# A raw-semaphore kernel for cross attention and a sparse top-4 mixture of experts, with on-chip routing, an entry ring and indirect gather/add

A Trainium2 kernel in raw Bass, reviewed for correctness before it was run.

## The reference

~~~python
import numpy as np
import jax
import jax.numpy as jnp
def _softmax(x, axis=-1):
    return jax.nn.softmax(x, axis=axis)
def _gelu(x):
    return jax.nn.gelu(x, approximate=True)
def _silu(x):
    return jax.nn.silu(x)
def _sigmoid(x):
    return jax.nn.sigmoid(x)
def _layernorm(x, axis=-1, eps=1e-05):
    m = jnp.mean(x, axis=axis, keepdims=True)
    v = jnp.var(x, axis=axis, keepdims=True)
    return (x - m) / jnp.sqrt(v + eps)
def _scatter_add(tgt, idx, src, axis=0):
    return tgt.at[idx].add(src)
def _segment_sum(src, seg, n):
    return jax.ops.segment_sum(src, seg, n)
kernel_name = 'mk_xattn_ffn_d1_seqx_r8_bac557'
def setup_inputs(seed: int=0):
    np.random.seed(seed)
    _w = jnp.asarray
    def _rec_inputs():
        import jax
        import jax.numpy as jnp
        _rk = jax.random.key(seed)
        x = -7.109e-05 + 0.9999 * jax.random.normal(jax.random.fold_in(_rk, 1), (16, 56, 512), jnp.float32)
        _lenS = 56 - jax.random.randint(jax.random.fold_in(_rk, 7), (16,), 0, max(1, 56 // 4) + 1, jnp.int32)
        _lenS2 = 1500 - jax.random.randint(jax.random.fold_in(_rk, 8), (16,), 0, max(1, 1500 // 4) + 1, jnp.int32)
        _ctx_4096P = jax.random.normal(jax.random.fold_in(_rk, 11), (16, 16, 512), jnp.float32)
        _ctx_4096c = jax.random.dirichlet(jax.random.fold_in(_rk, 511), 0.3 * jnp.ones((16,), jnp.float32), (16, 1500))
        _ctx_4096t = jnp.einsum('bsk,bkd->bsd', _ctx_4096c, _ctx_4096P)
        _ctx_4096t = _ctx_4096t * jax.lax.rsqrt(jnp.mean(jnp.square(_ctx_4096t)) + 1e-12) * 0.953939
        ctx_4096 = -2.6191e-05 + 0.999952 * (_ctx_4096t + 0.3 * jax.random.normal(jax.random.fold_in(_rk, 611), (16, 1500, 512), jnp.float32))
        return (x, ctx_4096)
    x, ctx_4096 = _rec_inputs()
    def _L0_xattn_setup():
        import jax, jax.numpy as jnp
        import numpy as np
        TEXT_DIM = 512
        FEATURE_DIM = 512
        def _xavier_uniform(key, shape):
            fan_in, fan_out = (shape[1], shape[0])
            limit = float(np.sqrt(6.0 / (fan_in + fan_out)))
            return jax.random.uniform(key, shape, jnp.float32, -limit, limit)
        key = jax.random.key(seed)
        k1, k2, k3, k4 = jax.random.split(key, 4)
        text = jax.random.normal(k1, (8, 256, TEXT_DIM), jnp.float32)
        features = jax.random.normal(k2, (8, 72, FEATURE_DIM), jnp.float32)
        Wq = _xavier_uniform(k3, (FEATURE_DIM, TEXT_DIM))
        bq = jnp.zeros((FEATURE_DIM,), jnp.float32)
        Wk = _xavier_uniform(k4, (FEATURE_DIM, FEATURE_DIM))
        bk = jnp.zeros((FEATURE_DIM,), jnp.float32)
        return {'text': text, 'features': features, 'Wq': Wq, 'bq': bq, 'Wk': Wk, 'bk': bk}
    _L0_xattn_all = _L0_xattn_setup()
    _L0_xattn_in = {k: v for k, v in _L0_xattn_all.items() if k in ('Wq', 'bq', 'Wk', 'bk')}
    del _L0_xattn_all
    def _L0_ffn_setup():
        import jax, jax.numpy as jnp
        import numpy as np
        H = 512
        I = 256
        E = 16
        TOPK = 4
        SI = 256
        key = jax.random.key(seed)
        ks = jax.random.split(key, 9)
        s = 0.02
        return {'hidden_states': jax.random.normal(ks[0], (2, 256, H), dtype=jnp.float32), 'gate_w': jax.random.normal(ks[1], (E, H), dtype=jnp.float32) * s, 'bias': jnp.zeros((E,), dtype=jnp.float32), 'Wg': jax.random.normal(ks[2], (E, I, H), dtype=jnp.float32) * s, 'Wu': jax.random.normal(ks[3], (E, I, H), dtype=jnp.float32) * s, 'Wd': jax.random.normal(ks[4], (E, H, I), dtype=jnp.float32) * s, 'Sg': jax.random.normal(ks[5], (SI, H), dtype=jnp.float32) * s, 'Su': jax.random.normal(ks[6], (SI, H), dtype=jnp.float32) * s, 'Sd': jax.random.normal(ks[7], (H, SI), dtype=jnp.float32) * s}
    _L0_ffn_all = _L0_ffn_setup()
    _L0_ffn_in = {k: v for k, v in _L0_ffn_all.items() if k in ('gate_w', 'bias', 'Wg', 'Wu', 'Wd', 'Sg', 'Su', 'Sd')}
    del _L0_ffn_all
    return {'x': x, 'ctx_4096': ctx_4096, 'L0_xattn_Wq': _L0_xattn_in['Wq'], 'L0_xattn_bq': _L0_xattn_in['bq'], 'L0_xattn_Wk': _L0_xattn_in['Wk'], 'L0_xattn_bk': _L0_xattn_in['bk'], 'L0_ffn_gate_w': _L0_ffn_in['gate_w'], 'L0_ffn_bias': _L0_ffn_in['bias'], 'L0_ffn_Wg': _L0_ffn_in['Wg'], 'L0_ffn_Wu': _L0_ffn_in['Wu'], 'L0_ffn_Wd': _L0_ffn_in['Wd'], 'L0_ffn_Sg': _L0_ffn_in['Sg'], 'L0_ffn_Su': _L0_ffn_in['Su'], 'L0_ffn_Sd': _L0_ffn_in['Sd']}
def reference(x, ctx_4096, L0_xattn_Wq, L0_xattn_bq, L0_xattn_Wk, L0_xattn_bk, L0_ffn_gate_w, L0_ffn_bias, L0_ffn_Wg, L0_ffn_Wu, L0_ffn_Wd, L0_ffn_Sg, L0_ffn_Su, L0_ffn_Sd):
    import jax
    import jax.numpy as jnp
    def _L0_xattn_ref(text, features, Wq, bq, Wk, bk):
        import jax, jax.numpy as jnp
        import numpy as np
        TEXT_DIM = 512
        FEATURE_DIM = 512
        def _xavier_uniform(key, shape):
            fan_in, fan_out = (shape[1], shape[0])
            limit = float(np.sqrt(6.0 / (fan_in + fan_out)))
            return jax.random.uniform(key, shape, jnp.float32, -limit, limit)
        Q = jnp.einsum('btx,dx->btd', text, Wq) + bq
        K = jnp.einsum('bpx,dx->bpd', features, Wk) + bk
        scale = 1.0 / jnp.sqrt(jnp.asarray(K.shape[-1], K.dtype))
        scores = jnp.einsum('btd,bpd->btp', Q, K) * scale
        attn = jax.nn.softmax(scores, axis=-1)
        attended = jnp.einsum('btp,bpd->btd', attn, features)
        return attended
    def _L0_ffn_ref(hidden_states, gate_w, bias, Wg, Wu, Wd, Sg, Su, Sd):
        import jax, jax.numpy as jnp
        import numpy as np
        H = 512
        I = 256
        E = 16
        TOPK = 4
        SI = 256
        orig_shape = hidden_states.shape
        x = hidden_states.reshape(-1, orig_shape[-1])
        scores = jax.nn.sigmoid(x @ gate_w.T) + bias
        topk_w, topk_idx = jax.lax.top_k(scores, TOPK)
        topk_w = topk_w / (jnp.sum(topk_w, axis=-1, keepdims=True) + 1e-20)
        cw = jnp.sum(jax.nn.one_hot(topk_idx, E, dtype=x.dtype) * topk_w[..., None], axis=1)
        g = jnp.einsum('th,eih->eti', x, Wg)
        u = jnp.einsum('th,eih->eti', x, Wu)
        z = jax.nn.silu(g) * u
        zw = z * cw.T[:, :, None]
        out = jnp.einsum('eti,ehi->th', zw, Wd)
        out = out + jax.nn.silu(x @ Sg.T) * (x @ Su.T) @ Sd.T
        return out.reshape(orig_shape)
    x = x + _L0_xattn_ref(_layernorm(x, axis=-1), ctx_4096, L0_xattn_Wq, L0_xattn_bq, L0_xattn_Wk, L0_xattn_bk)
    x = x + _L0_ffn_ref(_layernorm(x, axis=-1), L0_ffn_gate_w, L0_ffn_bias, L0_ffn_Wg, L0_ffn_Wu, L0_ffn_Wd, L0_ffn_Sg, L0_ffn_Su, L0_ffn_Sd)
    return x
_drawn_inputs = setup_inputs
def setup_inputs(seed=0):
    import zlib
    import numpy as np
    out = dict(_drawn_inputs(seed))
    spreads = {'L0_xattn_bq': (0.0, 0.467), 'L0_xattn_bk': (0.0, 0.8), 'L0_ffn_bias': (0.0, 0.599)}
    factors = {'L0_ffn_gate_w': 4.863, 'L0_ffn_Wg': 3.751, 'L0_ffn_Wu': 3.692, 'L0_ffn_Wd': 3.67}
    for name, (base, spread) in spreads.items():
        noise = np.random.default_rng([zlib.crc32(name.encode()), seed]).standard_normal(out[name].shape)
        drawn = base * np.exp(spread * noise) if base else spread * noise
        out[name] = jnp.asarray(drawn.astype(out[name].dtype))
    for name, factor in factors.items():
        out[name] = (out[name] * factor).astype(out[name].dtype)
    return out
~~~

## The kernel

A first version; none has passed the check yet.

The kernel processes the 16 sequences as eight pairs. It keeps attention, normalisation, the gate and the shared expert software-pipelined over five engines, and ordering comes only from counted semaphores. During the pair loop it ranks each token per expert and scatters (token, weight) entries into 1024-row expert regions in DRAM. It then computes a plan of active experts and their 128-row tiles. In a second phase it streams expert weights through two slots and entry tiles through an eight-slot ring, gathers the normalised rows, runs the expert, scales by the routing weight and adds the rows into the output.

~~~python
import concourse.bass as bass
from concourse import mybir
from contextlib import ExitStack
import numpy as np
BATCH, TEXT, DIM = 16, 56, 512
CTX = 1500
EXPERTS, INNER, TOPK = 16, 256, 4
P = 128
KD = DIM // P
KI = INNER // P
PAIRS = BATCH // 2
HALF = P // 2
PAIR_TOKENS = 2 * TEXT
TOKENS = BATCH * TEXT
ROW_TILE = 125
ROW_TILES = CTX // ROW_TILE
GROUPS = 3
PER_GROUP = ROW_TILES // GROUPS
CHUNKS = 3
CHUNK = CTX // CHUNKS
SPRAY = 112
SCALE = float(DIM) ** -0.5
EPS = 1e-5
REGION = 1024
TILES_MAX = -(-TOKENS // P)
DUMP = EXPERTS * REGION
RING = 8
WFREE = KD * 2 * INNER + KI * DIM
C_ID, C_TRI, C_IOTA, C_REGION = 0, P, 2 * P, 2 * P + EXPERTS
C_VALID = C_REGION + EXPERTS
C_DUMP = C_VALID + 1
C_TOK = C_DUMP + TOPK
C_THR = C_TOK + 1
C_ALL = C_THR + TILES_MAX
class Chain:
    def __init__(self, eng, sem):
        self.eng, self.sem, self.base, self.n = eng, sem, 0, 0
    def mark(self, ins):
        ins.then_inc(self.sem, 1)
        self.n += 1
    def link(self, ins):
        self.mark(ins)
        self.eng.wait_ge(self.sem, self.base + self.n)
    def body(self, start, i, per):
        self.base, self.n = start + i * per, 0
    def now(self):
        return self.base + self.n
def moe_attention_kernel(nc, x, ctx, ctx_t, wq_t, bq, wk, bk, gate_t, gate_b, experts, shared,
                         consts, entry_init, out):
    fp32, bf16 = mybir.dt.float32, mybir.dt.bfloat16
    i32, u32 = mybir.dt.int32, mybir.dt.uint32
    ALU, ACT, AX = mybir.AluOpType, mybir.ActivationFunctionType, mybir.AxisListType
    h_rows = nc.dram_tensor("h_rows", [TOKENS + P, DIM], fp32, kind="Internal").ap()
    entries = nc.dram_tensor("entries", [DUMP + PAIRS * TOPK * P, 2], i32, kind="Internal").ap()
    x_v = x.rearrange("(r b) t d -> b t r d", b=2)
    nat_v = ctx.rearrange("(r b) (p g c) d -> r g p b (c d)", b=2, g=GROUPS, c=PER_GROUP)
    es = ExitStack()
    with es:
        def sb(name, shape, dt=fp32):
            return es.enter_context(nc.sbuf_tensor(name, shape, dt))
        def sem(name):
            return es.enter_context(nc.semaphore(name))
        ctx_cols = sb("ctx_cols", [P, KD * 2 * CTX])
        ctx_rows = sb("ctx_rows", [P, GROUPS, 2, PER_GROUP * DIM])
        xs = sb("xs", [P, PAIRS, DIM])
        wq_sb = sb("wq_sb", [P, KD, DIM])
        wk_sb = sb("wk_sb", [P, KD, DIM])
        shared_sb = sb("shared_sb", [P, WFREE])
        gate_sb = sb("gate_sb", [P, KD, EXPERTS])
        gate_bias = sb("gate_bias", [P, EXPERTS])
        bq_sb = sb("bq_sb", [P, KD])
        bk_sb = sb("bk_sb", [P, KD])
        cst = sb("cst", [P, C_ALL])
        tri = sb("tri", [P, P], bf16)
        ones = sb("ones", [P, P], bf16)
        ones_row = sb("ones_row", [1, EXPERTS])
        zero_rows = sb("zero_rows", [P, DIM])
        neg_half = sb("neg_half", [P, 1])
        xn = sb("xn", [P, DIM])
        xn_t = sb("xn_t", [P, KD, P])
        q_t = sb("q_t", [P, KD, P])
        g_t = sb("g_t", [P, KD, P])
        probs = sb("probs", [P, CTX])
        probs_t = sb("probs_t", [P, ROW_TILES * P])
        h = sb("h", [P, DIM])
        h_t = sb("h_t", [P, KD, P])
        acc = sb("acc", [P, DIM])
        expo = sb("expo", [P, KI, P])
        expo1 = sb("expo1", [P, KI, P])
        recip = sb("recip", [P, KI, P])
        gated = sb("gated", [P, KI, P])
        z = sb("z", [P, KI, P])
        stats = sb("stats", [P, 6])
        mean_var = sb("mean_var", [P, 2])
        var_eps = sb("var_eps", [P, 1])
        rstd = sb("rstd", [P, 1])
        row_max = sb("row_max", [P, 1])
        max_c = sb("max_c", [P, 1])
        exp_bias = sb("exp_bias", [P, 1])
        row_sum = sb("row_sum", [P, 1])
        row_inv = sb("row_inv", [P, 1])
        c_sb = sb("c_sb", [P, 1])
        g_exp = sb("g_exp", [P, EXPERTS])
        g_exp1 = sb("g_exp1", [P, EXPERTS])
        g_sig = sb("g_sig", [P, EXPERTS])
        g_score = sb("g_score", [P, EXPERTS])
        top = sb("top", [P, 8])
        top_i = sb("top_i", [P, 8], u32)
        top_f = sb("top_f", [P, TOPK])
        w_sum = sb("w_sum", [P, 1])
        w_inv = sb("w_inv", [P, 1])
        onehot = sb("onehot", [P, TOPK, EXPERTS])
        picked = sb("picked", [P, EXPERTS])
        mask = sb("mask", [P, EXPERTS], bf16)
        base = sb("base", [P, EXPERTS])
        rank = sb("rank", [P, EXPERTS])
        rank_sel = sb("rank_sel", [P, TOPK, EXPERTS])
        place_f = sb("place_f", [P, TOPK])
        place = sb("place", [P, TOPK], i32)
        dump_at = sb("dump_at", [P, TOPK])
        token = sb("token", [P, 1])
        entry = sb("entry", [P, TOPK, 2], i32)
        cnt = sb("cnt", [1, EXPERTS])
        above = sb("above", [1, EXPERTS, TILES_MAX])
        n_tiles = sb("n_tiles", [1, EXPERTS])
        active = sb("active", [1, EXPERTS])
        incl = sb("incl", [1, EXPERTS])
        excl = sb("excl", [1, EXPERTS])
        turn = sb("turn", [1, EXPERTS, EXPERTS])
        turn_on = sb("turn_on", [1, EXPERTS, EXPERTS])
        turn_n = sb("turn_n", [1, EXPERTS, EXPERTS])
        turn_e = sb("turn_e", [1, EXPERTS, EXPERTS])
        plan_f = sb("plan_f", [1, 2 * EXPERTS + 2])
        plan = sb("plan", [1, 2 * EXPERTS + 2], i32)
        ring = sb("ring", [P, RING, 2], i32)
        take_at = sb("take_at", [P, 1], i32)
        add_at = sb("add_at", [P, 1], i32)
        taken = sb("taken", [P, DIM])
        taken_t = sb("taken_t", [P, KD, P])
        y_sb = sb("y_sb", [P, DIM])
        ident = cst[:, C_ID:C_ID + P]
        iota16 = cst[:, C_IOTA:C_IOTA + EXPERTS]
        region = cst[:, C_REGION:C_REGION + EXPERTS]
        valid = cst[:, C_VALID:C_VALID + 1]
        scores = es.enter_context(nc.psum_tensor("scores", [P, CHUNKS, 512], fp32))
        b3, b4, b5, b6, b7 = (es.enter_context(nc.psum_tensor(n, [P, 512], fp32))
                              for n in ("b3", "b4", "b5", "b6", "b7"))
        x_loaded, c_loaded = sem("x_loaded"), sem("c_loaded")
        wq_loaded, wk_loaded, sh_loaded = sem("wq_loaded"), sem("wk_loaded"), sem("sh_loaded")
        cols_loaded = [sem(f"cols_loaded{k}") for k in range(KD)]
        rows_loaded = [sem(f"rows_loaded{g}") for g in range(GROUPS)]
        cols_used, rows_used = sem("cols_used"), sem("rows_used")
        init_ready, init_stored = sem("init_ready"), sem("init_stored")
        var_ready, rstd_ready, xn_ready = sem("var_ready"), sem("rstd_ready"), sem("xn_ready")
        xt_ready, xnt_ready = sem("xt_ready"), sem("xnt_ready")
        q_ready, qt_ready, g_ready, gt_ready, c_read = (sem("q_ready"), sem("qt_ready"), sem("g_ready"),
                                                       sem("gt_ready"), sem("c_read"))
        scores_ready, bias_ready, probs_ready = sem("scores_ready"), sem("bias_ready"), sem("probs_ready")
        pt_ready, ptt_ready, attended_ready = sem("pt_ready"), sem("ptt_ready"), sem("attended_ready")
        x1_ready, h_ready, ht_ready, htt_ready = sem("x1_ready"), sem("h_ready"), sem("ht_ready"), sem("htt_ready")
        gate_ready, gexp_ready, mask_ready = sem("gate_ready"), sem("gexp_ready"), sem("mask_ready")
        rank_ready, rank_read, entries_ready = sem("rank_ready"), sem("rank_read"), sem("entries_ready")
        entries_stored, h_stored, acc_stored = sem("entries_stored"), sem("h_stored"), sem("acc_stored")
        up_ready, expo_ready, z_ready, y_ready, acc_ready = (sem("up_ready"), sem("expo_ready"), sem("z_ready"),
                                                             sem("y_ready"), sem("acc_ready"))
        plan_ready, entry_loaded, entry_free = sem("plan_ready"), sem("entry_loaded"), sem("entry_free")
        expert_loaded = [sem(f"expert_loaded{i}") for i in range(2)]
        expert_used = [sem(f"expert_used{i}") for i in range(2)]
        gathered, taken_used, tt_ready = sem("gathered"), sem("taken_used"), sem("tt_ready")
        ysb_ready, added = sem("ysb_ready"), sem("added")
        waited = sem("waited")
        dve_step, pool_step = sem("dve_step"), sem("pool_step")
        block = es.enter_context(nc.Block())
        def settle(eng):
            eng.sem_inc(waited, 1)
        expert_w = [ctx_cols[:, i * WFREE:(i + 1) * WFREE] for i in range(2)]
        @block.sync
        def _(sp):
            sp.dma_start(cst[:], consts).then_inc(c_loaded, 16)
            for b in range(2):
                sp.dma_start(xs[HALF * b:HALF * b + TEXT, :, :], x_v[b]).then_inc(x_loaded, 16)
            for b in range(2):
                sp.dma_start(xs[HALF * b + TEXT:HALF * (b + 1), :, :], entry_init[1]).then_inc(x_loaded, 16)
            sp.dma_start(wq_sb[:], wq_t).then_inc(wq_loaded, 16)
            sp.dma_start(bq_sb[:], bq).then_inc(wq_loaded, 16)
            sp.dma_start(wk_sb[:], wk).then_inc(wk_loaded, 16)
            sp.dma_start(bk_sb[:], bk).then_inc(wk_loaded, 16)
            def load_cols(r, k):
                sp.dma_start(ctx_cols[:, k * 2 * CTX:(k + 1) * 2 * CTX],
                             ctx_t[bass.ds(r, 1), k, :, :].rearrange("a p n -> (a p) n")).then_inc(cols_loaded[k], 16)
            def load_rows(r, g):
                v = nat_v[bass.ds(r, 1), g, :, :, :].rearrange("a p b n -> (a p) b n")
                sp.dma_start(ctx_rows[0:SPRAY, g, :, :], v[0:SPRAY]).then_inc(rows_loaded[g], 16)
                sp.dma_start(ctx_rows[SPRAY:ROW_TILE, g, :, :], v[SPRAY:ROW_TILE]).then_inc(rows_loaded[g], 16)
            for k in range(KD):
                load_cols(0, k)
            for g in range(GROUPS):
                load_rows(0, g)
            sp.dma_start(gate_sb[:], gate_t).then_inc(sh_loaded, 16)
            sp.dma_start(gate_bias[:], gate_b.to_broadcast([P, EXPERTS])).then_inc(sh_loaded, 16)
            sp.dma_start(shared_sb[:], shared).then_inc(sh_loaded, 16)
            sp.dma_start(entries[0:DUMP, :].rearrange("(p n) c -> p (n c)", p=P), entry_init[0]).then_inc(init_stored, 16)
            sp.wait_ge(init_ready, 1)
            sp.dma_start(h_rows[TOKENS:TOKENS + P, :], zero_rows[:]).then_inc(init_stored, 16)
            sp.dma_start(out[TOKENS:TOKENS + P, :], zero_rows[:]).then_inc(init_stored, 16)
            with sp.Fori(0, PAIRS - 1) as r:
                for k in range(KD):
                    sp.wait_ge(cols_used, r * KD + (k + 1))
                    load_cols(r + 1, k)
                for g in range(GROUPS):
                    sp.wait_ge(rows_used, r * GROUPS + (g + 1))
                    load_rows(r + 1, g)
            sp.wait_ge(cols_used, KD * PAIRS)
            sp.wait_ge(plan_ready, 1)
            sp.wait_ge(entries_stored, PAIRS * TOPK * 16)
            t = sp.alloc_register("sp_tile")
            sp.reg_mov(t, 0)
            with sp.Fori(0, EXPERTS // 2) as turn2:
                for s in range(2):
                    n = sp.value_load(plan[0:1, bass.ds(turn2 * 2 + s, 1)], min_val=0, max_val=TILES_MAX)
                    e = sp.value_load(plan[0:1, bass.ds(turn2 * 2 + (EXPERTS + s), 1)], min_val=0, max_val=EXPERTS - 1)
                    with sp.If(n > 0):
                        sp.wait_ge(expert_used[s], turn2)
                        sp.dma_start(expert_w[s], experts[bass.ds(e, 1), :, :].rearrange("a p n -> (a p) n")
                                     ).then_inc(expert_loaded[s], 16)
                        settle(sp)
                        with sp.Fori(0, n) as j:
                            tv = sp.snap(t, min_val=0, max_val=EXPERTS * TILES_MAX)
                            free, loaded = sp.snap(tv + 1), sp.snap(tv * 16)
                            slot, at = sp.snap(tv % RING), sp.snap((e * (REGION // P) + j) * P)
                            sp.wait_ge(entry_free, free)
                            sp.wait_ge(entry_loaded, loaded)
                            settle(sp)
                            sp.dma_start(ring[:, bass.ds(slot, 1), :].rearrange("p a c -> p (a c)"),
                                         entries[bass.ds(at, P), :]
                                         ).then_inc(entry_loaded, 16)
                            sp.reg_add(t, t, 1)
        @block.gpsimd
        def _(pool):
            nc.gpsimd.memset(neg_half[:], -0.5).then_inc(pool_step, 1)
            nc.gpsimd.memset(zero_rows[:], 0.0).then_inc(init_ready, 1)
            for _ in range(RING):
                nc.gpsimd.memset(ones_row[:], 1.0).then_inc(entry_free, 1)
            pool.wait_ge(pool_step, 1)
            def power(i):
                pool.wait_ge(var_ready, i + 1)
                nc.gpsimd.tensor_tensor(rstd[:], var_eps[:], neg_half[:], ALU.pow).then_inc(rstd_ready, 1)
            def scatter(r):
                pool.wait_ge(entries_ready, r + 1)
                settle(pool)
                for k in range(TOPK):
                    nc.gpsimd.indirect_dma_start(
                        entries[:, :], bass.IndirectOffsetOnAxis(ap=place[:, k:k + 1], axis=0),
                        entry[:, k, :], None).then_inc(entries_stored, 16)
            power(0)
            power(1)
            pool.wait_ge(init_stored, 48)
            with pool.Fori(1, PAIRS - 1) as p:
                power(p * 2)
                power(p * 2 + 1)
                scatter(p - 1)
            power(2 * PAIRS - 2)
            scatter(PAIRS - 2)
            power(2 * PAIRS - 1)
            scatter(PAIRS - 1)
            pool.wait_ge(plan_ready, 1)
            lead = pool.value_load(plan[0:1, 2 * EXPERTS + 1:2 * EXPERTS + 2], min_val=TOKENS * TOPK // P - 2,
                                   max_val=TOKENS * TOPK // P + EXPERTS)
            pool.wait_ge(h_stored, PAIRS * 32)
            pool.wait_ge(acc_stored, PAIRS * 32)
            def gather(t):
                pool.wait_ge(entry_loaded, (t + 1) * 16)
                nc.gpsimd.tensor_copy(take_at[:], ring[:, bass.ds(t % RING, 1), 0]).then_inc(pool_step, 1)
            def gather_start(t):
                pool.wait_ge(taken_used, t)
                settle(pool)
                nc.gpsimd.indirect_dma_start(taken[:], None, h_rows[:, :],
                                             bass.IndirectOffsetOnAxis(ap=take_at[:, 0:1], axis=0)
                                             ).then_inc(gathered, 16)
            def add(t):
                pool.wait_ge(ysb_ready, t + 1)
                pool.wait_ge(added, t * 16)
                settle(pool)
                nc.gpsimd.indirect_dma_start(out[:, :], bass.IndirectOffsetOnAxis(ap=add_at[:, 0:1], axis=0),
                                             y_sb[:], None, compute_op=ALU.add).then_inc(added, 16)
            def add_index(t):
                nc.gpsimd.tensor_copy(add_at[:], ring[:, bass.ds(t % RING, 1), 0]).then_inc(entry_free, 1)
            def take(t):
                pool.wait_ge(gathered, t * 16)
                gather(t)
                pool.wait_ge(pool_step, t + 2)
                gather_start(t)
            def give(t):
                pool.wait_ge(added, t * 16)
                add_index(t)
                pool.wait_ge(entry_free, t + (RING + 1))
                add(t)
            take(0)
            take(1)
            with pool.Fori(0, lead) as t:
                take(t + 2)
                give(t)
            pool.wait_ge(gathered, (lead + 2) * 16)
            gather_start(lead + 2)
            give(lead)
            give(lead + 1)
            pool.wait_ge(added, (lead + 2) * 16)
            pool.wait_ge(gathered, (lead + 3) * 16)
        @block.tensor
        def _(pe):
            def transposes(bank, src):
                for k in range(KD):
                    last = nc.tensor.transpose(bank[:, k * P:(k + 1) * P], src[:, k * P:(k + 1) * P], ident)
                return last
            def x_transpose(p, bank):
                pe.wait_ge(xn_ready, p + 1)
                transposes(bank, xn).then_inc(xt_ready, 1)
            def project(p):
                pe.wait_ge(xnt_ready, p + 1)
                for m in range(KD):
                    for k in range(KD):
                        last = nc.tensor.matmul(b6[:, m * P:(m + 1) * P], wq_sb[:, k, m * P:(m + 1) * P],
                                                xn_t[:, k, :], start=(k == 0), stop=(k == KD - 1))
                last.then_inc(q_ready, 1)
                pe.wait_ge(qt_ready, p + 1)
                for m in range(KD):
                    for k in range(KD):
                        last = nc.tensor.matmul(b7[:, m * P:(m + 1) * P], wk_sb[:, k, m * P:(m + 1) * P],
                                                q_t[:, k, :], start=(k == 0), stop=(k == KD - 1))
                last.then_inc(g_ready, 1)
            def project_bias(p):
                for k in range(KD):
                    last = nc.tensor.matmul(b3[:, 32:33], q_t[:, k, :], bk_sb[:, k:k + 1],
                                            start=(k == 0), stop=(k == KD - 1))
                last.then_inc(g_ready, 1)
            def score(p):
                pe.wait_ge(gt_ready, p + 1)
                pe.wait_ge(probs_ready, p)
                for k in range(KD):
                    pe.wait_ge(cols_loaded[k], (p + 1) * 16)
                    for n in range(CHUNKS):
                        for b in range(2):
                            at = (2 * k + b) * CTX + n * CHUNK
                            last = nc.tensor.matmul(scores[HALF * b:HALF * (b + 1), n, 0:CHUNK],
                                                    g_t[:, k, HALF * b:HALF * (b + 1)],
                                                    ctx_cols[:, at:at + CHUNK],
                                                    start=(k == 0), stop=(k == KD - 1))
                    last.then_inc(cols_used, 1)
            def attend(p):
                pe.wait_ge(probs_ready, p + 1)
                for g in range(GROUPS):
                    bank = (b4, b5)[g % 2]
                    if g == 1:
                        pe.wait_ge(rank_read, p)
                    if g == 2:
                        pe.wait_ge(ptt_ready, p * GROUPS + 1)
                    for c in range(PER_GROUP):
                        at = (g * PER_GROUP + c) * ROW_TILE
                        last = nc.tensor.transpose(bank[0:ROW_TILE, c * P:(c + 1) * P],
                                                   probs[:, at:at + ROW_TILE], ident)
                    last.then_inc(pt_ready, 1)
                for g in range(GROUPS):
                    pe.wait_ge(ptt_ready, p * GROUPS + (g + 1))
                    pe.wait_ge(rows_loaded[g], (p + 1) * 32)
                    for c in range(PER_GROUP):
                        for b in range(2):
                            at = (g * PER_GROUP + c) * P + HALF * b
                            first, end = g + c == 0, g * PER_GROUP + c == ROW_TILES - 1
                            last = nc.tensor.matmul(b3[HALF * b:HALF * (b + 1), :],
                                                    probs_t[0:ROW_TILE, at:at + HALF],
                                                    ctx_rows[0:ROW_TILE, g, b, c * DIM:(c + 1) * DIM],
                                                    start=first, stop=end)
                    last.then_inc(rows_used, 1)
            def h_transpose(r):
                pe.wait_ge(h_ready, r + 1)
                transposes(b4, h).then_inc(ht_ready, 1)
            def gate(r):
                pe.wait_ge(htt_ready, r + 1)
                for k in range(KD):
                    last = nc.tensor.matmul(b3[:, 0:EXPERTS], h_t[:, k, :], gate_sb[:, k, :],
                                            start=(k == 0), stop=(k == KD - 1))
                last.then_inc(gate_ready, 1)
            def ranks(r):
                pe.wait_ge(mask_ready, r + 1)
                nc.tensor.matmul(b5[:, 0:EXPERTS], tri[:], mask[:], start=True, stop=True)
                nc.tensor.matmul(b5[:, EXPERTS:2 * EXPERTS], ones[:], mask[:], start=True, stop=True
                                 ).then_inc(rank_ready, 1)
            def up(w, src_t):
                for i in range(KI):
                    bank = (b6, b7)[i]
                    for half in range(2):
                        for k in range(KD):
                            at = (2 * k + half) * INNER + i * P
                            last = nc.tensor.matmul(bank[:, half * P:(half + 1) * P], w[:, at:at + P],
                                                    src_t[:, k, :], start=(k == 0), stop=(k == KD - 1))
                    last.then_inc(up_ready, 1)
            def down(w, uses):
                for i in range(KI):
                    pe.wait_ge(z_ready, uses * KI + (i + 1))
                    at = KD * 2 * INNER + i * DIM
                    last = nc.tensor.matmul(b3[:, :], z[:, i, :], w[:, at:at + DIM],
                                            start=(i == 0), stop=(i == KI - 1))
                last.then_inc(y_ready, 1)
            def shared_expert(r):
                up(shared_sb, h_t)
                down(shared_sb, r)
            pe.wait_ge(c_loaded, 16)
            x_transpose(0, b5)
            pe.wait_ge(wq_loaded, 32)
            pe.wait_ge(wk_loaded, 32)
            project(0)
            project_bias(0)
            score(0)
            x_transpose(1, b5)
            pe.wait_ge(gt_ready, 1)
            project(1)
            pe.wait_ge(c_read, 1)
            project_bias(1)
            pe.wait_ge(sh_loaded, 48)
            pe.wait_ge(c_read, 2)
            attend(0)
            with pe.Fori(1, PAIRS - 1) as p:
                score(p)
                h_transpose(p - 1)
                x_transpose(p + 1, b5)
                gate(p - 1)
                project(p + 1)
                pe.wait_ge(gexp_ready, p)
                project_bias(p + 1)
                ranks(p - 1)
                pe.wait_ge(gt_ready, p + 2)
                pe.wait_ge(c_read, p + 2)
                shared_expert(p - 1)
                pe.wait_ge(acc_ready, p)
                attend(p)
            last_pair = PAIRS - 1
            score(last_pair)
            h_transpose(last_pair - 1)
            gate(last_pair - 1)
            ranks(last_pair - 1)
            pe.wait_ge(gexp_ready, last_pair)
            attend(last_pair)
            up(shared_sb, h_t)
            pe.wait_ge(x1_ready, PAIRS)
            down(shared_sb, last_pair - 1)
            h_transpose(last_pair)
            pe.wait_ge(acc_ready, last_pair)
            gate(last_pair)
            ranks(last_pair)
            pe.wait_ge(gexp_ready, PAIRS)
            shared_expert(last_pair)
            def tile_transpose(t):
                pe.wait_ge(gathered, (t + 1) * 16)
                transposes(b4, taken).then_inc(taken_used, 1)
            pe.wait_ge(plan_ready, 1)
            t = pe.alloc_register("pe_tile")
            pe.reg_mov(t, 0)
            tile_transpose(0)
            with pe.Fori(0, EXPERTS // 2) as turn2:
                for s in range(2):
                    n = pe.value_load(plan[0:1, bass.ds(turn2 * 2 + s, 1)], min_val=0, max_val=TILES_MAX)
                    with pe.If(n > 0):
                        pe.wait_ge(expert_loaded[s], (turn2 + 1) * 16)
                        settle(pe)
                        with pe.Fori(0, n) as j:
                            tv = pe.snap(t, min_val=0, max_val=EXPERTS * TILES_MAX)
                            pe.wait_ge(tt_ready, tv + 1)
                            up(expert_w[s], taken_t)
                            tile_transpose(tv + 1)
                            pe.wait_ge(acc_ready, PAIRS)
                            pe.wait_ge(ysb_ready, tv)
                            down(expert_w[s], tv + PAIRS)
                            pe.reg_add(t, t, 1)
                        pe.wait_ge(y_ready, pe.snap(t, min_val=0, max_val=EXPERTS * TILES_MAX) + PAIRS)
                        pe.sem_inc(expert_used[s], 1)
        @block.scalar
        def _(act):
            def copy_x_t(p, bank):
                act.wait_ge(xt_ready, p + 1)
                nc.scalar.copy(xn_t[:].rearrange("p k n -> p (k n)"), bank[:, :]).then_inc(xnt_ready, 1)
            def copy_g_t(p):
                act.wait_ge(g_ready, 2 * p + 1)
                nc.scalar.copy(g_t[:].rearrange("p k n -> p (k n)"), b7[:, :]).then_inc(gt_ready, 1)
            def softmax(p):
                act.wait_ge(bias_ready, p + 1)
                nc.scalar.activation(probs[:].rearrange("p (n c) -> p n c", n=CHUNKS), scores[:, :, 0:CHUNK],
                                     ACT.Exp, bias=exp_bias[:], scale=SCALE, accum_out=row_sum[:]
                                     ).then_inc(probs_ready, 1)
            def copy_probs_t(p):
                for g in range(GROUPS):
                    act.wait_ge(pt_ready, p * GROUPS + (g + 1))
                    nc.scalar.copy(probs_t[0:ROW_TILE, g * PER_GROUP * P:(g + 1) * PER_GROUP * P],
                                   (b4, b5)[g % 2][0:ROW_TILE, :]).then_inc(ptt_ready, 1)
            def copy_h_t(r):
                act.wait_ge(ht_ready, r + 1)
                nc.scalar.copy(h_t[:].rearrange("p k n -> p (k n)"), b4[:, :]).then_inc(htt_ready, 1)
            def store_pair(r, src, dst, done):
                for b in range(2):
                    act.dma_start(dst[bass.ds(r * PAIR_TOKENS + b * TEXT, TEXT), :],
                                  src[HALF * b:HALF * b + TEXT, :]).then_inc(done, 16)
            def gate_exp(r):
                act.wait_ge(gate_ready, r + 1)
                nc.scalar.activation(g_exp[:], b3[:, 0:EXPERTS], ACT.Exp, scale=-1.0).then_inc(gexp_ready, 1)
            def up_exp(uses):
                for i in range(KI):
                    act.wait_ge(up_ready, uses * KI + (i + 1))
                    nc.scalar.activation(expo[:, i, :], (b6, b7)[i][:, 0:P], ACT.Exp, scale=-1.0
                                         ).then_inc(expo_ready, 1)
            copy_x_t(0, b5)
            copy_g_t(0)
            copy_x_t(1, b5)
            softmax(0)
            copy_g_t(1)
            copy_probs_t(0)
            with act.Fori(1, PAIRS - 1) as p:
                act.wait_ge(h_ready, p)
                store_pair(p - 1, h, h_rows, h_stored)
                copy_h_t(p - 1)
                copy_x_t(p + 1, b5)
                gate_exp(p - 1)
                softmax(p)
                copy_g_t(p + 1)
                up_exp(p - 1)
                copy_probs_t(p)
                act.wait_ge(acc_ready, p)
                store_pair(p - 1, acc, out, acc_stored)
            last_pair = PAIRS - 1
            act.wait_ge(h_ready, last_pair)
            store_pair(last_pair - 1, h, h_rows, h_stored)
            copy_h_t(last_pair - 1)
            gate_exp(last_pair - 1)
            softmax(last_pair)
            copy_probs_t(last_pair)
            up_exp(last_pair - 1)
            act.wait_ge(h_ready, PAIRS)
            store_pair(last_pair, h, h_rows, h_stored)
            copy_h_t(last_pair)
            act.wait_ge(acc_ready, last_pair)
            store_pair(last_pair - 1, acc, out, acc_stored)
            gate_exp(last_pair)
            up_exp(last_pair)
            act.wait_ge(acc_ready, PAIRS)
            store_pair(last_pair, acc, out, acc_stored)
            act.wait_ge(plan_ready, 1)
            total = act.value_load(plan[0:1, 2 * EXPERTS:2 * EXPERTS + 1], min_val=TOKENS * TOPK // P,
                                   max_val=TOKENS * TOPK // P + EXPERTS)
            def copy_taken_t(t):
                act.wait_ge(taken_used, t + 1)
                nc.scalar.copy(taken_t[:].rearrange("p k n -> p (k n)"), b4[:, :]).then_inc(tt_ready, 1)
            copy_taken_t(0)
            with act.Fori(0, total) as t:
                up_exp(t + PAIRS)
                copy_taken_t(t + 1)
                act.wait_ge(y_ready, t + (PAIRS + 1))
                act.wait_ge(added, t * 16)
                act.wait_ge(entry_loaded, (t + 1) * 16)
                nc.scalar.activation(y_sb[:], b3[:, :], ACT.Copy,
                                     scale=ring[:, bass.ds(t % RING, 1), 1].bitcast(fp32)).then_inc(ysb_ready, 1)
        @block.vector
        def _(dve):
            ch = Chain(dve, dve_step)
            def normalise(i, src, dst, done):
                settle(dve)
                ch.link(nc.vector.bn_stats(stats[:], src))
                settle(dve)
                ch.link(nc.vector.bn_aggr(mean_var[:], stats[:]))
                nc.vector.tensor_scalar_add(var_eps[:], mean_var[:, 1:2], EPS).then_inc(var_ready, 1)
                dve.wait_ge(rstd_ready, i + 1)
                nc.vector.tensor_scalar(dst[:], src, mean_var[:, 0:1], rstd[:], ALU.subtract, ALU.mult
                                        ).then_inc(done, 1)
            def pair_x(p):
                return xs[:, bass.ds(p, 1), :].rearrange("p a n -> p (a n)")
            def norm_x(p, i):
                if not isinstance(p, int) or p > 0:
                    dve.wait_ge(xt_ready, p)
                normalise(i, pair_x(p), xn, xn_ready)
            def finish_attention(r, i):
                dve.wait_ge(probs_ready, r + 1)
                ch.link(nc.vector.reciprocal(row_inv[:], row_sum[:]))
                dve.wait_ge(rows_used, (r + 1) * GROUPS)
                nc.vector.scalar_tensor_tensor(pair_x(r), b3[:, :], row_inv[:], pair_x(r), ALU.mult, ALU.add
                                               ).then_inc(x1_ready, 1)
                dve.wait_ge(x1_ready, r + 1)
                dve.wait_ge(h_stored, r * 32)
                dve.wait_ge(ht_ready, r)
                normalise(i, pair_x(r), h, h_ready)
            def score_max(p):
                dve.wait_ge(cols_used, (p + 1) * KD)
                ch.link(nc.vector.reduce_max(row_max[:], scores[:, :, 0:CHUNK], axis=AX.XY))
                dve.wait_ge(c_read, p + 1)
                ch.link(nc.vector.tensor_scalar(max_c[:], row_max[:], c_sb[:], -SCALE, ALU.add, ALU.mult))
                nc.vector.scalar_tensor_tensor(exp_bias[:], c_sb[:], SCALE, max_c[:], ALU.mult, ALU.add
                                               ).then_inc(bias_ready, 1)
            def add_q_bias(p):
                dve.wait_ge(q_ready, p + 1)
                nc.vector.tensor_tensor(q_t[:], b6[:, :].rearrange("p (k n) -> p k n", k=KD),
                                        bq_sb[:].unsqueeze(2).to_broadcast([P, KD, P]), ALU.add
                                        ).then_inc(qt_ready, 1)
            def read_c(p):
                dve.wait_ge(g_ready, 2 * p + 2)
                dve.wait_ge(bias_ready, p)
                nc.vector.tensor_copy(c_sb[:], b3[:, 32:33]).then_inc(c_read, 1)
            def route(r):
                dve.wait_ge(gexp_ready, r + 1)
                ch.link(nc.vector.tensor_scalar_add(g_exp1[:], g_exp[:], 1.0))
                ch.link(nc.vector.reciprocal(g_sig[:], g_exp1[:]))
                ch.link(nc.vector.tensor_tensor(g_score[:], g_sig[:], gate_bias[:], ALU.add))
                settle(dve)
                ch.link(nc.vector.max(top[:], g_score[:]))
                settle(dve)
                ch.link(nc.vector.max_index(top_i[:], top[:], g_score[:]))
                ch.mark(nc.vector.reduce_sum(w_sum[:], top[:, 0:TOPK], axis=AX.X))
                ch.link(nc.vector.tensor_copy(top_f[:], top_i[:, 0:TOPK]))
                ch.link(nc.vector.tensor_tensor(onehot[:], iota16.unsqueeze(1).to_broadcast([P, TOPK, EXPERTS]),
                                                top_f[:].unsqueeze(2).to_broadcast([P, TOPK, EXPERTS]),
                                                ALU.is_equal))
                ch.link(nc.vector.reduce_sum(picked[:], onehot[:].rearrange("p k e -> p e k"), axis=AX.X))
                nc.vector.tensor_scalar(mask[:], picked[:], valid, None, ALU.mult).then_inc(mask_ready, 1)
                ch.link(nc.vector.tensor_scalar_add(w_inv[:], w_sum[:], 1e-20))
                ch.link(nc.vector.reciprocal(w_sum[:], w_inv[:]))
                dve.wait_ge(entries_stored, r * (TOPK * 16))
                nc.vector.tensor_scalar(entry[:, :, 1].bitcast(fp32), top[:, 0:TOPK], w_sum[:], None, ALU.mult)
            def enter(r):
                dve.wait_ge(rank_ready, r + 1)
                nc.vector.tensor_tensor(rank[:], b5[:, 0:EXPERTS], base[:], ALU.add)
                ch.mark(nc.vector.tensor_tensor(base[:], b5[:, EXPERTS:2 * EXPERTS], base[:], ALU.add))
                ch.link(nc.vector.tensor_copy(entry[:, :, 0], token[:].to_broadcast([P, TOPK])))
                ch.link(nc.vector.tensor_tensor(rank_sel[:], onehot[:],
                                                rank[:].unsqueeze(1).to_broadcast([P, TOPK, EXPERTS]), ALU.mult))
                ch.link(nc.vector.reduce_sum(place_f[:], rank_sel[:], axis=AX.X))
                nc.vector.scalar_tensor_tensor(place[:], place_f[:], valid, dump_at[:], ALU.mult, ALU.add
                                               ).then_inc(entries_ready, 1)
                nc.vector.tensor_scalar_add(dump_at[:], dump_at[:], float(TOPK * P))
                nc.vector.tensor_scalar_add(token[:], token[:], float(PAIR_TOKENS)).then_inc(rank_read, 1)
            def silu_times_up(uses):
                for i in range(KI):
                    bank = (b6, b7)[i]
                    dve.wait_ge(expo_ready, uses * KI + (i + 1))
                    ch.link(nc.vector.tensor_scalar_add(expo1[:, i, :], expo[:, i, :], 1.0))
                    ch.link(nc.vector.reciprocal(recip[:, i, :], expo1[:, i, :]))
                    ch.link(nc.vector.tensor_tensor(gated[:, i, :], bank[:, 0:P], recip[:, i, :], ALU.mult))
                    nc.vector.tensor_tensor(z[:, i, :], bank[:, P:2 * P], gated[:, i, :], ALU.mult
                                            ).then_inc(z_ready, 1)
            def add_shared(r):
                dve.wait_ge(y_ready, r + 1)
                dve.wait_ge(acc_stored, r * 32)
                nc.vector.tensor_tensor(acc[:], b3[:, :], pair_x(r), ALU.add).then_inc(acc_ready, 1)
            dve.wait_ge(c_loaded, 16)
            nc.vector.tensor_copy(tri[:], cst[:, C_TRI:C_TRI + P])
            nc.vector.memset(ones[:], 1.0)
            nc.vector.tensor_copy(base[:], region)
            nc.vector.tensor_copy(dump_at[:], cst[:, C_DUMP:C_DUMP + TOPK])
            ch.link(nc.vector.tensor_copy(token[:], cst[:, C_TOK:C_TOK + 1]))
            dve.wait_ge(x_loaded, 64)
            dve.wait_ge(wq_loaded, 32)
            norm_x(0, 0)
            add_q_bias(0)
            read_c(0)
            norm_x(1, 1)
            score_max(0)
            add_q_bias(1)
            read_c(1)
            dve.wait_ge(sh_loaded, 48)
            def body(p):
                finish_attention(p - 1, p * 2)
                if not isinstance(p, int):
                    norm_x(p + 1, p * 2 + 1)
                score_max(p)
                route(p - 1)
                if not isinstance(p, int):
                    add_q_bias(p + 1)
                    read_c(p + 1)
                enter(p - 1)
            start, per = ch.now(), 28
            with dve.Fori(1, PAIRS - 1) as p:
                ch.body(start, p - 1, per)
                body(p)
                silu_times_up(p - 1)
                add_shared(p - 1)
                assert ch.n == per, ch.n
            last_pair = PAIRS - 1
            ch.base, ch.n = start + (PAIRS - 2) * per, 0
            body(last_pair)
            finish_attention(last_pair, 2 * PAIRS - 1)
            silu_times_up(last_pair - 1)
            add_shared(last_pair - 1)
            route(last_pair)
            enter(last_pair)
            dve.wait_ge(rank_read, PAIRS)
            ch.link(nc.vector.tensor_tensor(cnt[:], base[0:1, :], region[0:1, :], ALU.subtract))
            ch.link(nc.vector.tensor_tensor(above[:], cnt[:].unsqueeze(2).to_broadcast([1, EXPERTS, TILES_MAX]),
                                            cst[0:1, C_THR:C_ALL].unsqueeze(1).to_broadcast([1, EXPERTS, TILES_MAX]),
                                            ALU.is_gt))
            ch.link(nc.vector.reduce_sum(n_tiles[:], above[:], axis=AX.X))
            ch.mark(nc.vector.reduce_sum(plan_f[0:1, 2 * EXPERTS:2 * EXPERTS + 1], n_tiles[:], axis=AX.X))
            ch.link(nc.vector.tensor_scalar_min(active[:], n_tiles[:], 1.0))
            ch.link(nc.vector.tensor_tensor_scan(incl[:], cst[0:1, C_ID:C_ID + 1].to_broadcast([1, EXPERTS]),
                                                 active[:], 0.0, ALU.mult, ALU.add))
            ch.link(nc.vector.tensor_tensor(excl[:], incl[:], active[:], ALU.subtract))
            wide = [1, EXPERTS, EXPERTS]
            ch.link(nc.vector.tensor_tensor(turn[:], excl[:].unsqueeze(1).to_broadcast(wide),
                                            iota16[0:1, :].unsqueeze(2).to_broadcast(wide), ALU.is_equal))
            ch.link(nc.vector.tensor_tensor(turn_on[:], turn[:], active[:].unsqueeze(1).to_broadcast(wide), ALU.mult))
            ch.mark(nc.vector.tensor_tensor(turn_n[:], turn_on[:], n_tiles[:].unsqueeze(1).to_broadcast(wide), ALU.mult))
            ch.link(nc.vector.tensor_tensor(turn_e[:], turn_on[:], iota16[0:1, :].unsqueeze(1).to_broadcast(wide),
                                            ALU.mult))
            ch.mark(nc.vector.tensor_scalar_add(plan_f[0:1, 2 * EXPERTS + 1:], plan_f[0:1, 2 * EXPERTS:2 * EXPERTS + 1], -2.0))
            ch.mark(nc.vector.reduce_sum(plan_f[0:1, 0:EXPERTS], turn_n[:], axis=AX.X))
            ch.link(nc.vector.reduce_sum(plan_f[0:1, EXPERTS:2 * EXPERTS], turn_e[:], axis=AX.X))
            nc.vector.tensor_copy(plan[:], plan_f[:]).then_inc(plan_ready, 1)
            silu_times_up(last_pair)
            add_shared(last_pair)
            dve.wait_ge(plan_ready, 1)
            total = dve.value_load(plan[0:1, 2 * EXPERTS:2 * EXPERTS + 1], min_val=TOKENS * TOPK // P,
                                   max_val=TOKENS * TOPK // P + EXPERTS)
            start, per = ch.now(), 3 * KI
            with dve.Fori(0, total) as t:
                ch.body(start, t, per)
                silu_times_up(t + PAIRS)
                assert ch.n == per
def _constants():
    q = np.arange(P)
    c = np.zeros((P, C_ALL), np.float32)
    c[:, C_ID:C_ID + P] = np.eye(P)
    c[:, C_TRI:C_TRI + P] = q[:, None] < q[None, :]
    c[:, C_IOTA:C_IOTA + EXPERTS] = np.arange(EXPERTS)
    c[:, C_REGION:C_REGION + EXPERTS] = np.arange(EXPERTS) * REGION
    real = (q % HALF) < TEXT
    c[:, C_VALID] = real
    for k in range(TOPK):
        c[:, C_DUMP + k] = np.where(real, 0, DUMP + k * P + q)
    c[:, C_TOK] = (q // HALF) * TEXT + np.minimum(q % HALF, TEXT - 1)
    c[:, C_THR:C_ALL] = np.arange(TILES_MAX) * P
    lists = np.zeros((P, DUMP // P, 2), np.int32)
    lists[:, :, 0] = TOKENS + np.arange(DUMP // P)[None, :] % P
    return c, lists.reshape(P, -1), np.zeros((HALF - TEXT, PAIRS, DIM), np.float32)
def kernel(**inputs):
    import concourse.bacc as _bacc
    from concourse.bass_utils import run_bass_kernel_spmd as _run
    a = {k: np.asarray(v) for k, v in inputs.items()}
    ctx = a["ctx_4096"]
    ctx_t = ctx.reshape(PAIRS, 2, ROW_TILE, ROW_TILES, KD, P).transpose(0, 4, 5, 1, 3, 2)
    def split(w):
        return w.reshape(KD, P, -1).transpose(1, 0, 2)
    def expert(wg, wu, wd):
        gu = np.stack([wg.swapaxes(-1, -2), wu.swapaxes(-1, -2)], -2)
        lead = gu.shape[:-3]
        gu = np.moveaxis(gu.reshape(*lead, KD, P, 2 * INNER), -3, -2).reshape(*lead, P, -1)
        dn = wd.swapaxes(-1, -2).reshape(*lead, KI, P, DIM)
        dn = np.moveaxis(dn, -3, -2).reshape(*lead, P, -1)
        return np.concatenate([gu, dn], -1)
    c, lists, pad = _constants()
    arrays = {
        "x": a["x"], "ctx": ctx, "ctx_t": ctx_t.reshape(PAIRS, KD, P, 2 * CTX),
        "wq_t": split(a["L0_xattn_Wq"].T), "bq": a["L0_xattn_bq"].reshape(KD, P).T,
        "wk": split(a["L0_xattn_Wk"]), "bk": a["L0_xattn_bk"].reshape(KD, P).T,
        "gate_t": split(a["L0_ffn_gate_w"].T), "gate_b": a["L0_ffn_bias"].reshape(1, EXPERTS),
        "experts": expert(a["L0_ffn_Wg"], a["L0_ffn_Wu"], a["L0_ffn_Wd"]),
        "shared": expert(a["L0_ffn_Sg"], a["L0_ffn_Su"], a["L0_ffn_Sd"]),
        "consts": c, "lists": lists, "pad": pad,
    }
    nc = _bacc.Bacc("TRN2", target_bir_lowering=False, num_devices=1)
    ins, aps = {}, {}
    for name, v in arrays.items():
        v = np.ascontiguousarray(v)
        ins[f"in_{name}"] = v
        aps[name] = nc.dram_tensor(f"in_{name}", v.shape, mybir.dt.from_np(v.dtype), kind="ExternalInput").ap()
    out = nc.dram_tensor("out_0", [TOKENS + P, DIM], mybir.dt.float32, kind="ExternalOutput").ap()
    moe_attention_kernel(nc, aps["x"], aps["ctx"], aps["ctx_t"], aps["wq_t"], aps["bq"], aps["wk"], aps["bk"],
                         aps["gate_t"], aps["gate_b"], aps["experts"], aps["shared"], aps["consts"],
                         (aps["lists"], aps["pad"]), out)
    r = _run(nc, [ins], core_ids=[0])
    return np.asarray(r.results[0]["out_0"])[:TOKENS].reshape(BATCH, TEXT, DIM)
~~~

## The check

The check is the build for the chip, then a run in the instruction-level simulator with its race detector on. The run must end, and the outputs must be finite and agree with the reference within bounds. The ways it can end:

A. it passes
B. a data race: two accesses to the same memory (SBUF, PSUM or DRAM) that nothing orders, a PSUM bank conflict among them
C. a semaphore race: a wait that different increments can meet, or an increment or clear that is not ordered with a wait and can change what the wait sees
D. deadlock or hang: instructions wait on each other for ever, whether the build finds the cycle, the simulator stops, or the run times out
E. NaN or inf turns up in an output or on the way
F. wrong values: finite, but they differ from the reference by more than the check allows
G. a read of memory that was never written or still holds another tile's data, or an access out of bounds
H. the build refuses the kernel: no space, an operand or instruction that the hardware rules do not allow, or a check of the builder such as low-precision accumulation
I. the chip stops the program with an error

## The review, before the run

**Space and build.** SBUF comes to about 190 KB per partition. PSUM uses three banks for `scores` and five for `b3` to `b7`. About 65 semaphores are used. No operand takes two PSUM inputs, and no matmul output exceeds one bank.

**Pair loop, checked safe.**
- `b3`: gate logits are freed by `gexp_ready`, column 32 by `c_read`, the down output by `acc_ready`, and the attention output by `x1_ready` or the later `h_ready`.
- `b4`/`b5`: `ptt_ready`, `htt_ready`, `xnt_ready` and `rank_read` cover each reuse.
- `b6`/`b7`: `qt_ready`, `gt_ready` and `z_ready` cover each reuse.
- The two score halves share banks but sit in different quadrants. Under the Trainium skill's "PSUM — Partial Sum Buffer" page, their `start` flags do not disturb each other.
- `ch.n` is 28 per trip, matching `per`. The power order 2p, 2p+1, then 14 and 15 matches between DVE and Pool.
- `h`, `acc`, `entry` and `place` wait for full DMA totals (`r * 32`, `r * 64`) before they are rewritten.

**Expert phase, liveness.** Pool needs entry t+2 before `give(t)`. If that entry lies two turns ahead, SP needs `expert_used`, which follows `down(t)`. That needs `ysb_ready >= t` and, through the transpose before it, `gathered >= (t+2)*16`, and Pool has passed both before it needs entry t+2, so there is no cycle. The extra gather at `lead + 2` feeds the extra transpose, and the final counts match.

**Ring reuse: the least trusted place.** Slot t % 8 has three users:
- SP writes it.
- Pool reads column 0 in `take` and `add_index`.
- ScalarE reads column 1 through `scale=ring[:, bass.ds(t % RING, 1), 1]`.

SP reuses the slot for tile t+8 when `entry_free >= t + 9`. That count is reached by `add_index(t)`, whose `.then_inc(entry_free, 1)` fires when Pool's own copy ends. Before it, Pool has waited for `added >= t*16`, which proves that ScalarE finished tile t-1. It has also waited for `taken_used >= t+2`, which comes from `tile_transpose(tv + 1)`. PE issues that transpose before `down` of tile t, so ScalarE's read for tile t may still lie ahead. The `ysb_ready` wait that would prove the read done is in `add(t)`, after the release.

The only other brake is `sp.wait_ge(expert_used[s], turn2)`. It lets SP run one whole turn ahead. It also does not cover the scale read of the last tile of turn i-2, because PE increments `expert_used` after `y_ready`.

From turn 2 on, the DMA for t+8 is therefore unordered with the read for t once two neighbouring active turns hold eight tiles together. For turns 0 and 1 the figure is nine. The routing bias spread of 0.599 against a sigmoid skews the load, so the strongest expert should take six or seven tiles. A seven-tile turn next to any active turn normally suffices.

In time the two are also close. ScalarE's scale read and the release share the trigger `added >= t*16`, and `down(t)` may still be running.

**Entry positions, wrong as well.** `dump_at` starts at 0 for real rows, but `tensor_scalar_add(dump_at[:], dump_at[:], float(TOPK * P))` adds 512 to all rows each pair. `place = place_f * valid + dump_at` then shifts real entries by 512·r. Pair 2 of expert e lands in the region of expert e+1. The maximum is 15360 + 895 + 3584 = 19839, below 20480, so nothing goes out of bounds. Overlapping scatters of different pairs are ordered by `entries_stored`. Even a run without a reported race would give finite but wrong routed sums, which rules out a pass. The comparison comes only after the simulated run.

**Numerics and initialisation.** The pad rows of `x` are zero and normalise to zero in `xn`. `exp` arguments are modest. Every list entry that is read was initialised, with weight 0 and unique dump rows.

Chances: A 1%, B 62%, C 4%, D 3%, E 1%, F 21%, G 2%, H 5%, I 1%.

Forecast: B.

## The result

The version failed with a data race.

~~~text
RaceCondition: Single-core race (core 0)
WRITE(ones_row) without proper synchronization with prior op WRITE(ones_row) which is Pool instruction #7, but this WRITE is only synchronized with Pool instructions through #4.
Prior Instruction I-327 :  PL Memset out=[dt.float32@ones_row_set:[[16, 1], [1, 16]]] mode=Const constant=1065353216  update:S[entry_free]++1
Current Instruction I-328 :  PL Memset out=[dt.float32@ones_row_set:[[16, 1], [1, 16]]] mode=Const constant=1065353216  update:S[entry_free]++1
~~~

## The repair

A later version passed the same check. Against the failing version:

~~~diff
--- before.py
+++ after.py
@@ -29,7 +29,8 @@
 C_ID, C_TRI, C_IOTA, C_REGION = 0, P, 2 * P, 2 * P + EXPERTS
 C_VALID = C_REGION + EXPERTS
 C_DUMP = C_VALID + 1
-C_TOK = C_DUMP + TOPK
+C_STEP = C_DUMP + TOPK
+C_TOK = C_STEP + 1
 C_THR = C_TOK + 1
 C_ALL = C_THR + TILES_MAX
 class Chain:
@@ -73,7 +74,6 @@
         cst = sb("cst", [P, C_ALL])
         tri = sb("tri", [P, P], bf16)
         ones = sb("ones", [P, P], bf16)
-        ones_row = sb("ones_row", [1, EXPERTS])
         zero_rows = sb("zero_rows", [P, DIM])
         neg_half = sb("neg_half", [P, 1])
         xn = sb("xn", [P, DIM])
@@ -229,6 +229,7 @@
                             free, loaded = sp.snap(tv + 1), sp.snap(tv * 16)
                             slot, at = sp.snap(tv % RING), sp.snap((e * (REGION // P) + j) * P)
                             sp.wait_ge(entry_free, free)
+                            settle(sp)
                             sp.wait_ge(entry_loaded, loaded)
                             settle(sp)
                             sp.dma_start(ring[:, bass.ds(slot, 1), :].rearrange("p a c -> p (a c)"),
@@ -239,8 +240,7 @@
         def _(pool):
             nc.gpsimd.memset(neg_half[:], -0.5).then_inc(pool_step, 1)
             nc.gpsimd.memset(zero_rows[:], 0.0).then_inc(init_ready, 1)
-            for _ in range(RING):
-                nc.gpsimd.memset(ones_row[:], 1.0).then_inc(entry_free, 1)
+            pool.sem_inc(entry_free, RING)
             pool.wait_ge(pool_step, 1)
             def power(i):
                 pool.wait_ge(var_ready, i + 1)
@@ -278,7 +278,6 @@
                                              bass.IndirectOffsetOnAxis(ap=take_at[:, 0:1], axis=0)
                                              ).then_inc(gathered, 16)
             def add(t):
-                pool.wait_ge(ysb_ready, t + 1)
                 pool.wait_ge(added, t * 16)
                 settle(pool)
                 nc.gpsimd.indirect_dma_start(out[:, :], bass.IndirectOffsetOnAxis(ap=add_at[:, 0:1], axis=0),
@@ -292,6 +291,7 @@
                 gather_start(t)
             def give(t):
                 pool.wait_ge(added, t * 16)
+                pool.wait_ge(ysb_ready, t + 1)
                 add_index(t)
                 pool.wait_ge(entry_free, t + (RING + 1))
                 add(t)
@@ -630,7 +630,7 @@
                 ch.link(nc.vector.reduce_sum(place_f[:], rank_sel[:], axis=AX.X))
                 nc.vector.scalar_tensor_tensor(place[:], place_f[:], valid, dump_at[:], ALU.mult, ALU.add
                                                ).then_inc(entries_ready, 1)
-                nc.vector.tensor_scalar_add(dump_at[:], dump_at[:], float(TOPK * P))
+                nc.vector.tensor_scalar(dump_at[:], dump_at[:], cst[:, C_STEP:C_STEP + 1], None, ALU.add)
                 nc.vector.tensor_scalar_add(token[:], token[:], float(PAIR_TOKENS)).then_inc(rank_read, 1)
             def silu_times_up(uses):
                 for i in range(KI):
@@ -729,6 +729,7 @@
     c[:, C_VALID] = real
     for k in range(TOPK):
         c[:, C_DUMP + k] = np.where(real, 0, DUMP + k * P + q)
+    c[:, C_STEP] = np.where(real, 0, TOPK * P)
     c[:, C_TOK] = (q // HALF) * TEXT + np.minimum(q % HALF, TEXT - 1)
     c[:, C_THR:C_ALL] = np.arange(TILES_MAX) * P
     lists = np.zeros((P, DUMP // P, 2), np.int32)
~~~

## Which parts matter

Each of these was run through the same check:

- the repair without its part at lines 76 to 76 (from `ones_row = sb("ones_row", [1, EXPERTS])`) of the failing version: passed the check
- the repair without its part at lines 281 to 281 (from `pool.wait_ge(ysb_ready, t + 1)`) of the failing version: passed the check
- only the part of the repair at lines 232 to 243 (from `sp.wait_ge(entry_loaded, loaded)`) of the failing version: failed with a data race ("RaceCondition: Single-core race (core 0) / WRITE(ring) without proper synchronization with prior op READ(ring) which is Activation instruction #117, but this WRITE is only synchronized with Activation instructions through #115. The current op is SDMA packets on HWDGE queue of SP (qSPDynamicHW) engines 0,1,2,3,4,5,6,7,8,9,10,11,12,13,14,15 (#106 on engine 0). / Prior Instruction I-1404 : ACT Activation out=[dt.float32@y_sb_set:[[512, 128], [1, 512]]] in=[dt.float32@b3_set:[[512, 128], [1, 512]], 0, dt.float32@ring_set:R[Activation_tmp_1402][[16, 128], [2,")
- the repair without its part at lines 295 to 295 (from `add_index(t)`) of the failing version: read memory that it had not written, or went out of bounds ("RuntimeError: Attempt to read data for sbuf tensor y_sb (id: 82) accessed memory that's uninitialized")
- the repair without its part at lines 633 to 732 (from `nc.vector.tensor_scalar_add(dump_at[:], dump_at[:], float(TOPK * P))`) of the failing version: gave wrong values ("output 0 (16, 56, 512): relative error 6.395e-01 (under 2e-2 is asked for); farthest at (4, 11, 158): 4.571868419647217 for -1.66865873336792")
- only the part of the repair at lines 32 to 32 (from `C_TOK = C_DUMP + TOPK`) of the failing version: failed with a data race, as before

## Why

**The fault.** After two other memsets, Pool runs `for _ in range(RING):` around `nc.gpsimd.memset(ones_row[:], 1.0).then_inc(entry_free, 1)`. `RING` is 8, so eight memsets write the same `[1, EXPERTS]` bytes one after another. Each increments `entry_free`, but Pool waits for none of these increments inside the loop. The only wait nearby, `pool.wait_ge(pool_step, 1)`, comes after the loop and covers the `neg_half` memset alone.

The race detector does not take program order on Pool as completion of the earlier write. It therefore finds two adjacent memsets, I-327 and I-328, writing `ones_row` unordered. The prior one is Pool instruction #7, and the current one is known to follow only "through #4". The report does not say which trip of the loop the pair belongs to.

The memsets exist only for their increments. No line reads `ones_row`; the eight counts are the starting credits that say all ring slots are empty.

**What removes it.** The part at lines 232 to 243 replaces the loop with `pool.sem_inc(entry_free, RING)`. The count is still 8, so `sp.wait_ge(entry_free, free)` and `pool.wait_ge(entry_free, t + (RING + 1))` keep their meaning, and no write to `ones_row` is left to race. This is a cure. The credits vouch for no earlier data, so nothing is lost by taking them off an engine instruction.

That part alone no longer produces the `ones_row` report. It also adds a `settle(sp)` between two waits on SP, and no run separates that line from the `sem_inc`. The code edit itself shows that the deleted memsets are what mattered for this report.

**What lay behind it.** With only that part, the check stops at a second race: a WRITE(ring) by an SP DMA against a READ(ring) by the activation that writes `y_sb`. In the failing version `give(t)` runs `add_index(t)`, which releases the slot through `entry_free`, before `add(t)` waits for `ysb_ready`. ScalarE may still be reading the weight in column 1.

The repair puts `pool.wait_ge(ysb_ready, t + 1)` ahead of `add_index(t)`. The increment sits on the reading activation itself, so the release now follows the read.

Leaving out the part at line 295 gave an uninitialised read of `y_sb`, not the ring race. In that variant the old wait in `add` was gone too, so nothing held the add until `y_sb` was written.

The third fault is `dump_at`. It grew by 512 per pair for real rows as well, shifting their entries by 512·r. Without the part at lines 633 to 732 the result is wrong, with relative error 6.395e-01. `C_STEP`, zero for real rows, cures this; the part at line 32 only provides its column and alone leaves the race as before.

**What does not matter.** Deleting the `ones_row` allocation (line 76) and deleting the old wait in `add` (line 281) are tidying. The check passes with either one left undone. Leaving both undone together is not run.

**Not settled.** No run adds the early `ysb_ready` wait alone to the `sem_inc` change, so its credit for the ring race rests on the code. Whether the extra `settle(sp)` is needed is also open.

## On a chip

The reported overlap should do no harm on a chip: every memset writes 1.0 to the same single-partition bytes, which nothing reads, and the Trainium skill's "GPSIMD Engine Reference" gives one partition to one core; no chip run is shown. The ring race behind it could do real harm, since by the code a DMA may replace a routing weight that ScalarE is still reading.

## The review in hindsight

The letter was right, but the reported place was missed. The review never mentions `ones_row`. It reasoned "SP reuses the slot for tile t+8 when `entry_free >= t + 9`", which takes eight starting credits as given, and did not look at the instructions that supply them.

Those are a Python loop of eight memsets into one buffer with no wait between them. Elsewhere the kernel uses `ch.link` to wait after dependent VectorE steps, so a same-engine rewrite with no wait stood out and needed its own check. It also runs at Pool's start, far earlier than any ring reuse, so it is reported first.

The place it did name, the ring slot released by `add_index(t)` before the `ysb_ready` wait, is a real race. The run with only the part at lines 232 to 243 reports that pair. Its estimate of how many tiles the neighbouring turns need is not tested by any run.

The `dump_at` shift was also right: leaving that part out gave wrong values. The farthest element is in batch 4, which belongs to pair 2; that fits the arithmetic but does not prove it.

## What to carry to other kernels

Check start-up code as closely as the main loop: a dummy engine write used only to raise a semaphore is still a write, and repeating it on one buffer on Pool without a wait was a race to the checker here. When a semaphore count is meant only as a starting credit, check that no data stands behind it before giving it with a plain semaphore increment, which does not show that earlier engine work has completed unless a wait for that work or an explicit drain stands before it. When a slot is released, list every reader of it and see that a wait or an explicit drain before the release, or the release's own increment, covers each reader's completion. Removing the first reported race may uncover others, so keep tracing past it.
